# A change to a kernel

A Trainium2 kernel in raw Bass. Each change is traced through the code before it is run; then its result is given, and at the end why.

## The reference

~~~python
import numpy as np
import jax
import jax.numpy as jnp
def _softmax(x, axis=-1):
    return jax.nn.softmax(x, axis=axis)
def _gelu(x):
    return jax.nn.gelu(x, approximate=True)
def _silu(x):
    return jax.nn.silu(x)
def _sigmoid(x):
    return jax.nn.sigmoid(x)
def _layernorm(x, axis=-1, eps=1e-05):
    m = jnp.mean(x, axis=axis, keepdims=True)
    v = jnp.var(x, axis=axis, keepdims=True)
    return (x - m) / jnp.sqrt(v + eps)
def _scatter_add(tgt, idx, src, axis=0):
    return tgt.at[idx].add(src)
def _segment_sum(src, seg, n):
    return jax.ops.segment_sum(src, seg, n)
kernel_name = 'mk_adaln_d1_jaxref_r8_40161d'
def setup_inputs(seed: int=0):
    np.random.seed(seed)
    _w = jnp.asarray
    def _L0_attn_setup():
        import jax, jax.numpy as jnp
        import numpy as np
        B, L, E, H = (4, 128, 128, 16)
        D = E // H
        SPARSITY = 0.4
        NEG_INF = jnp.float32(-1e+30)
        key = jax.random.key(seed)
        ks = jax.random.split(key, 8)
        s = 0.02
        return {'hidden_states': jax.random.normal(ks[0], (B, L, E), jnp.float32), 'qkv_w': jax.random.normal(ks[1], (3 * E, E), jnp.float32) * s, 'qkv_b': jax.random.normal(ks[2], (3 * E,), jnp.float32) * s, 'r_w1': jax.random.normal(ks[3], (E // 4, E), jnp.float32) * s, 'r_b1': jax.random.normal(ks[4], (E // 4,), jnp.float32) * s, 'r_w2': jax.random.normal(ks[5], (H, E // 4), jnp.float32) * s, 'r_b2': jax.random.normal(ks[6], (H,), jnp.float32) * s}
    _L0_attn_in = _L0_attn_setup()
    def _L0_ffn_setup():
        import jax, jax.numpy as jnp
        import numpy as np
        B, T, D, E = (4, 128, 128, 8)
        HD = 4 * D
        key = jax.random.key(seed)
        k1, k2, k3, k4 = jax.random.split(key, 4)
        std = 0.5 * D ** (-0.5)
        bound = 3.0 ** 0.5 * std
        x = jax.random.normal(k1, (B, T, D), dtype=jnp.float32)
        router_w = jax.random.normal(k2, (E, D), dtype=jnp.float32) * 0.02
        expert_fc = jax.random.uniform(k3, (E, D, HD), dtype=jnp.float32, minval=-bound, maxval=bound)
        expert_proj = jax.random.normal(k4, (E, D, HD), dtype=jnp.float32) * 0.02
        return {'x': x, 'router_w': router_w, 'expert_fc': expert_fc, 'expert_proj': expert_proj}
    _L0_ffn_in = _L0_ffn_setup()
    _L0_c = _w((lambda *s: np.random.randn(*s).astype(np.float32) * 0.05)(1, 128))
    _L0_wmod = _w((lambda *s: np.random.randn(*s).astype(np.float32) * 0.05)(128, 6 * 128) * 128 ** (-0.5))
    _d = {'L0_attn_hidden_states': _L0_attn_in['hidden_states'], 'L0_attn_qkv_w': _L0_attn_in['qkv_w'], 'L0_attn_qkv_b': _L0_attn_in['qkv_b'], 'L0_attn_r_w1': _L0_attn_in['r_w1'], 'L0_attn_r_b1': _L0_attn_in['r_b1'], 'L0_attn_r_w2': _L0_attn_in['r_w2'], 'L0_attn_r_b2': _L0_attn_in['r_b2'], 'L0_ffn_router_w': _L0_ffn_in['router_w'], 'L0_ffn_expert_fc': _L0_ffn_in['expert_fc'], 'L0_ffn_expert_proj': _L0_ffn_in['expert_proj'], 'L0_c': _L0_c, 'L0_wmod': _L0_wmod}
    _x0 = _d['L0_attn_hidden_states']
    _d['L0_attn_hidden_states'] = jax.random.normal(jax.random.fold_in(jax.random.key(seed), 1), (1, 2048, 128), dtype=_x0.dtype)
    del _x0
    return _d
def reference(L0_attn_hidden_states, L0_attn_qkv_w, L0_attn_qkv_b, L0_attn_r_w1, L0_attn_r_b1, L0_attn_r_w2, L0_attn_r_b2, L0_ffn_router_w, L0_ffn_expert_fc, L0_ffn_expert_proj, L0_c, L0_wmod):
    def _L0_attn_ref(hidden_states, qkv_w, qkv_b, r_w1, r_b1, r_w2, r_b2):
        import jax, jax.numpy as jnp
        import numpy as np
        B, L, E, H = (4, 128, 128, 16)
        D = E // H
        SPARSITY = 0.4
        NEG_INF = jnp.float32(-1e+30)
        bsz, tgt_len, embed_dim = hidden_states.shape
        qkv = (hidden_states @ qkv_w.T + qkv_b).reshape(bsz, tgt_len, 3, H, D)
        qkv = jnp.transpose(qkv, (2, 0, 3, 1, 4))
        q, k, v = (qkv[0], qkv[1], qkv[2])
        h1 = jax.nn.relu(hidden_states @ r_w1.T + r_b1)
        routing_logits = jax.nn.sigmoid(h1 @ r_w2.T + r_b2)
        routing_scores = jax.nn.sigmoid(routing_logits)
        attn = jnp.einsum('bhqd,bhkd->bhqk', q, k) / jnp.sqrt(jnp.float32(D))
        k_keep = max(1, int(tgt_len * SPARSITY))
        rs_t = jnp.transpose(routing_scores, (0, 2, 1))
        _, top_idx = jax.lax.top_k(rs_t, k_keep)
        keep = jnp.zeros((bsz, H, tgt_len), dtype=bool)
        keep = keep.at[jnp.arange(bsz)[:, None, None], jnp.arange(H)[None, :, None], top_idx].set(True)
        sparse = jnp.where(keep[:, :, None, :], attn, NEG_INF)
        w = jax.nn.softmax(sparse.astype(jnp.float32), axis=-1).astype(q.dtype)
        out = jnp.einsum('bhqk,bhkd->bhqd', w, v)
        out = jnp.transpose(out, (0, 2, 1, 3)).reshape(bsz, tgt_len, embed_dim)
        return out
    def _L0_ffn_ref(x, router_w, expert_fc, expert_proj):
        import jax, jax.numpy as jnp
        import numpy as np
        B, T, D, E = (4, 128, 128, 8)
        HD = 4 * D
        logits = jnp.einsum('btd,ed->bte', x, router_w)
        probs = jax.nn.softmax(logits, axis=-1)
        expert_ids = jnp.argmax(probs, axis=-1)
        mask = jax.nn.one_hot(expert_ids, E, dtype=x.dtype)
        h = jnp.einsum('btd,edh->ebth', x, expert_fc)
        h = jnp.square(jax.nn.relu(h))
        out_e = jnp.einsum('ebth,edh->ebtd', h, expert_proj)
        output = jnp.einsum('ebtd,bte->btd', out_e, mask)
        return output
    x = L0_attn_hidden_states
    mod = (_silu(L0_c) @ L0_wmod).reshape(L0_c.shape[0], 6, 1, -1)
    sa, ca, ga, sb, cb, gb = (mod[:, 0], mod[:, 1], mod[:, 2], mod[:, 3], mod[:, 4], mod[:, 5])
    ga = (2 * (ga >= 0) - 1) * jnp.maximum(jnp.abs(ga), 0.25)
    gb = (2 * (gb >= 0) - 1) * jnp.maximum(jnp.abs(gb), 0.25)
    h = _layernorm(x, axis=-1) * (1 + ca) + sa
    x = x + ga * _L0_attn_ref(h, L0_attn_qkv_w, L0_attn_qkv_b, L0_attn_r_w1, L0_attn_r_b1, L0_attn_r_w2, L0_attn_r_b2)
    h = _layernorm(x, axis=-1) * (1 + cb) + sb
    x = x + gb * _L0_ffn_ref(h, L0_ffn_router_w, L0_ffn_expert_fc, L0_ffn_expert_proj)
    return x
_drawn_inputs = setup_inputs
def setup_inputs(seed=0):
    import zlib
    import numpy as np
    out = dict(_drawn_inputs(seed))
    spreads = {}
    factors = {'L0_attn_qkv_w': 8.0,
     'L0_attn_qkv_b': 8.0,
     'L0_attn_r_w1': 8.0,
     'L0_attn_r_b1': 8.0,
     'L0_attn_r_w2': 8.0}
    for name, (base, spread) in spreads.items():
        noise = np.random.default_rng([zlib.crc32(name.encode()), seed]).standard_normal(out[name].shape)
        drawn = base * np.exp(spread * noise) if base else spread * noise
        out[name] = jnp.asarray(drawn.astype(out[name].dtype))
    for name, factor in factors.items():
        out[name] = (out[name] * factor).astype(out[name].dtype)
    return out
~~~

## The kernel

This version passes the check below. Parts that the changes do not touch are left out, as marked.

~~~python
import itertools
from contextlib import ExitStack
import concourse.bass as bass
from concourse import mybir
P = 128
F32 = mybir.dt.float32
BF16 = mybir.dt.bfloat16
FP16 = mybir.dt.float16
I32 = mybir.dt.int32
U32 = mybir.dt.uint32
ALU = mybir.AluOpType
ACT = mybir.ActivationFunctionType
AX = mybir.AxisListType
L = 2048
E = 128
H = 16
D = E // H
KEEP = int(L * 0.4)
NT = L // P
NP = H // 2
RH = E // 4
EPS = 1e-5
REM = KEEP - 6 * P
GAP = P - REM
BLOCKS = 7
SHARED = 3
STEPS = 13
EVEN_ORDER = [0, 1, 2, 4, 5, 6, 3]
ODD_ORDER = [3, 0, 1, 2, 4, 5, 6]
STEP_BLOCK = EVEN_ORDER + ODD_ORDER[1:]
NOT_KEPT = 1023.0
PARTS = 3
KROWS = 6 * D
SROWS = KROWS + PARTS
SUNITS = 64
TURNED = [4, 5, 6, 0, 1, 2]
STEP_COLUMN = [TURNED.index(x) for x in EVEN_ORDER[:6]] + [6] + [7 + TURNED.index(x) for x in ODD_ORDER[1:]]
SCORE_COLS = [[(3 * P, 6 * P + REM), (0, 3 * P)], [(10 * P, 13 * P), (6 * P + GAP, 10 * P)]]
LEAD = 46
UNITS = list(range(SUNITS))
for after, kind in ((60, "turn_k"), (54, "turn_m_even"), (22, "turn_m_odd"), (9, "index"), (5, "turn_o")):
    UNITS.insert(after + 1, kind)
RING = 3
NE = 8
HD = 4 * E
SLOT_TILES = NT + NE
assert len(UNITS) % RING == 0
ROUNDS = 11
CHUNKS = 8
CT = L // CHUNKS
# ... lines 51 to 84 left out
def has(i, step):
    return not isinstance(i, int) or 0 <= i + step < NP
def product(engine, factor, i):
    return factor * i if isinstance(i, int) else engine.snap(factor * i)
def build(nc, x, w_q, w_kv, b_q, b_kv, w_r1, b_r1, w_r2, b_r2, c_col, wmod, w_route, w_fc, w_proj, const, out):
    _, at = constants()
    NCONST = const.shape[1]
    q_parts_dram = nc.dram_tensor("q_parts_dram", (H, PARTS, D, L), BF16, kind="Internal").ap()
    kv_dram = nc.dram_tensor("kv_dram", (L * H, 2 * D), F32, kind="Internal").ap()
    slots_dram = nc.dram_tensor("slots_dram", (SLOT_TILES * P, E), F32, kind="Internal").ap()
    y_dram = nc.dram_tensor("y_dram", (SLOT_TILES * P, E), F32, kind="Internal").ap()
    with ExitStack() as ctx:
        def sb(name, shape, dt=F32):
            return ctx.enter_context(nc.sbuf_tensor(name, shape, dt))
        def ps(name, shape, dt=F32):
            return ctx.enter_context(nc.psum_tensor(name, shape, dt))
        def sem(name):
            return ctx.enter_context(nc.semaphore(name))
        X = sb("X", [P, NT, E])
        C = sb("C", [P, NCONST])
        WQ = sb("WQ", [P, E])
        WKV = sb("WKV", [P, 2 * E])
# ... lines 107 to 109 left out
        WMOD = sb("WMOD", [P, 6 * E])
        BQ = sb("BQ", [P, 1])
        BKV = sb("BKV", [P, 2 * E])
# ... lines 113 to 127 left out
        XN = sb("XN", [P, NT, E])
        HT = sb("HT", [P, SLOT_TILES * P])
        H1 = sb("H1", [P, 512])
        R0 = sb("R0", [P, CT])
        R = sb("R", [P, CT])
        QBUF = sb("QBUF", [P, 3 * L + PARTS * L // 2])
        QF = QBUF[:, 0:L]
        QR = QBUF[:, L:3 * L].rearrange("p (a l) -> p a l", a=2)
        QP = QBUF[:, 3 * L:].bitcast(BF16).rearrange("p (a l) -> p a l", a=PARTS)
        WE = QBUF[:, 0:NE * 2 * HD].rearrange("p (n c) -> p n c", n=NE)
        KV = sb("KV", [P, NT, 2 * E])
# ... lines 139 to 144 left out
        GT = sb("GT", [P, CT])
        EQ = sb("EQ", [P, CT])
# ... lines 147 to 152 left out
        ABUF = sb("ABUF", [P, 2 * L])
        rP = sb("rP", [P, NT])
        rA = sb("rA", [P, NT])
        BP = sb("BP", [P, 2, 2, NT * BLOCKS], FP16)
# ... lines 157 to 160 left out
        G = sb("G", [P, 2, STEPS, 2 * D])
        KR = sb("KR", [P, 2, 2, STEPS, D])
        KS = sb("KS", [P, 2, STEPS, 64], BF16)
        RS = sb("RS", [P, 2, P], BF16)
        VS = sb("VS", [P, 2, STEPS, 32])
        KTM = sb("KTM", [P, 2, STEPS * P], BF16)
        KTE = sb("KTE", [P, 2, STEPS * P], BF16)
        QSM = sb("QSM", [P, 2, L], BF16)
        QSE = sb("QSE", [P, 2, L], BF16)
        identb = sb("identb", [P, P], BF16)
        MXU = sb("MXU", [P, 2, SUNITS])
        NM = sb("NM", [P, 3, 2 * NT])
        SM = sb("SM", [P, 2, PARTS, NT], BF16)
        MT = sb("MT", [PARTS * NT, 2, P], BF16)
        PR = sb("PR", [P, 2, L])
# ... lines 176 to 179 left out
        OS = sb("OS", [P, 512])
        REC = sb("REC", [P, 4, 4, 2])
        AT = sb("AT", [P, NT, E])
# ... lines 183 to 187 left out
        WROUTE = sb("WROUTE", [P, NE])
# ... lines 189 to 191 left out
        LM = sb("LM", [P, 4, NT])
        LE = KTM[:, 0, 0:2 * 6 * P].bitcast(F32).rearrange("p (a c) -> p a c", a=6)
        OH = sb("OH", [P, NE, NT])
        OHB = sb("OHB", [P, NE * NT], BF16)
        TOT = sb("TOT", [P, NE, NT])
        CUM = sb("CUM", [P, 1 + NE * NT])
        EN = sb("EN", [P, 6, NE])
        ENI = sb("ENI", [P, 2, NE], I32)
        SLB = sb("SLB", [P, NE, NT])
        SLC = sb("SLC", [P, NE, NT])
        slotF = sb("slotF", [P, NT])
        slot = sb("slot", [P, NT], I32)
        TE = KTM[:, 1, 0:2 * SLOT_TILES * NE].bitcast(F32).rearrange("p (s e) -> p s e", e=NE)
        TEF = sb("TEF", [P, SLOT_TILES])
        TEI = sb("TEI", [P, SLOT_TILES], I32)
# ... lines 207 to 209 left out
        WB = QSM[:, :, :].bitcast(F32)
        RELU = QSE[:, :, :].bitcast(F32)
        RL, R2 = RELU[:, 0, :].rearrange("p (a c) -> p a c", a=2), RELU[:, 1, :].rearrange("p (a c) -> p a c", a=2)
        WFC, WPROJ = WB[:, :, 0:HD], WB[:, :, HD:]
        YG = XN[:, :, :]
        HS = KV[:, :, :].rearrange("p t c -> p (t c)")[:, 0:SLOT_TILES * P].rearrange("p (t e) -> p t e", e=E)
        H2T = AT[:, :, :].rearrange("p t e -> p (t e)")
        YS = PR[:, :, :].rearrange("p a c -> p (a c)")[:, 0:SLOT_TILES * P].rearrange("p (t e) -> p t e", e=E)
        ST = ps("ST", [P, 2, 1024])
        SC = ps("SC", [P, RING, 512])
        OP = ps("OP", [P, 512])
        MP, MI = SC[:, 1, :], SC[:, 2, :]
        def bank(pos):
            return SC[:, pos % RING, :]
        def bank16(pos):
            return SC[:, pos % RING, :].bitcast(BF16)
        def cc(name):
            a, b = at[name]
            return C[:, a:b]
        ident, same_head, before = cc("ident"), cc("same_head"), cc("before")
# ... lines 230 to 271 left out
        v_ready = sem("v_ready")
# ... lines 273 to 303 left out
        exp_done = sem("exp_done")
        pv_done = sem("pv_done")
        o_copied = sem("o_copied")
# ... lines 307 to 349 left out
        LEAD_UNITS = list(range(36)) + ["turn_m_even"] + list(range(36, LEAD))
        KT1_POS = len(LEAD_UNITS) % RING
        @block.sync
        def _(sp):
# ... lines 354 to 363 left out
            for part in range(PARTS):
                sp.dma_start(q_parts_dram[:, part, :, :], QP[:, part, :]).then_inc(qparts_out, 16)
            sp.wait_ge(kv_biased, NT // 2)
            sp.dma_start(kv_t, KV[:, :, :]).then_inc(kv_out, 16)
            sp.wait_ge(qparts_out, 16 * PARTS)
            sp.wait_ge(init_pool, 5)
            def load_q(dst, i, par, loaded):
                for e in range(2):
                    src = q_parts_dram[bass.ds(2 * i + e, 1), :, :, :].rearrange("h a d l -> (h a d) l")
                    for row, n in ((0, 3), (3, 2), (5, 1)):
                        sp.dma_start(dst[64 * e + D * row:64 * e + D * (row + n), par, :],
                                     src[0:D * n, :]).then_inc(loaded, 16)
            def m_rows(i, par, e):
                sp.wait_ge([mt_even, mt_odd][e], i + 1)
                dst = QSE[64 * e + KROWS:64 * e + SROWS, par, :].rearrange("a (t q) -> a t q", q=P)
                sp.dma_start(dst, MT[:, e, :]).then_inc([mrow_even, mrow_odd][e], 16)
            def feed(i, b):
                if has(i, 1):
                    if has(i, -1):
                        sp.wait_ge(st_filled, 2 * STEPS * i)
                    load_q(QSE, i + 1, 1 - b, [qse_even, qse_odd][1 - b])
                m_rows(i, b, 1)
                if has(i, 2):
                    sp.wait_ge(s_filled, SUNITS * (i + 1))
                    load_q(QSM, i + 2, b, [qsm_even, qsm_odd][b])
                if has(i, 1):
                    m_rows(i + 1, 1 - b, 0)
# ... lines 391 to 416 left out
        def _(pool):
# ... lines 418 to 421 left out
            pool.wait_ge(pool_step, next_step())
            nc.gpsimd.memset(VS[:, :, :, :], 0.0).then_inc(pool_step, 1)
            pool.wait_ge(pool_step, next_step())
            nc.gpsimd.memset(RS[:, :, :], 0.0).then_inc(init_pool, 1)
# ... lines 426 to 439 left out
            for b in range(2):
# ... lines 441 to 443 left out
                pool.wait_ge(pool_step, next_step())
                nc.gpsimd.memset(VS[:, b, 0:6, D:D + 1], 1.0).then_inc(pool_step, 1)
                pool.wait_ge(pool_step, next_step())
                nc.gpsimd.memset(VS[:, b, 7:13, 16 + D:16 + D + 1], 1.0).then_inc(pool_step, 1)
                pool.wait_ge(pool_step, next_step())
                nc.gpsimd.tensor_copy(VS[0:64, b, 6, D:D + 1], holds[0:64, :]).then_inc(pool_step, 1)
                pool.wait_ge(pool_step, next_step())
                nc.gpsimd.tensor_copy(VS[64:128, b, 6, 16 + D:16 + D + 1], holds[64:128, :]).then_inc(pool_step, 1)
                pool.wait_ge(pool_step, next_step())
            pool.wait_ge(w_in, 16 * 9)
            def add_bias(n):
                pool.wait_ge(kv_ready, n + 1)
                kv2 = KV[:, 2 * n:2 * n + 2, :]
                nc.gpsimd.tensor_tensor(kv2, kv2, BKV[:, :].rearrange("p (a c) -> p a c", a=1).to_broadcast([P, 2, 2 * E]),
                                        ALU.add).then_inc(kv_biased, 1)
# ... lines 459 to 468 left out
            def onehot(i, b):
                pool.wait_ge(idx_mm, i - 1)
                pool.wait_ge(prep_ready, i)
                pool.sem_inc(paced, 1)
                nc.gpsimd.tensor_copy(rP[:, :], rF[:, :, bass.ds(2 * i, 1)].rearrange("p t a -> p (t a)"))\
                    .then_inc(places_taken, 1)
                pool.wait_ge(places_taken, i - 1)
                pool.sem_inc(paced, 1)
                for t in range(NT):
                    last = nc.gpsimd.tensor_scalar(A1[:, b, 0, t, :], place16[:, :], rP[:, t:t + 1], None, ALU.is_equal)
                last.then_inc(onehot_ready, 1)
            def gathers(i, b):
                pool.wait_ge(idx_ready, i + 1)
                if has(i, -1):
                    pool.wait_ge(v_ready, i)
                    pool.sem_inc(paced, 1)
                for s in range(STEPS):
                    pool.indirect_dma_start(
                        G[:, b, s, :], None, kv_dram, bass.IndirectOffsetOnAxis(ap=idx[:, b, s:s + 1].bitcast(U32), axis=0),
                        bounds_check=L * H - 1, oob_is_err=False).then_inc(gathered, 16)
            def prep(i, b):
                pool.wait_ge(gathered, 16 * STEPS * (i + 1))
                pool.sem_inc(paced, 1)
                k = G[:, b, :, 0:D]
# ... lines 493 to 495 left out
                def rep(ap, n):
                    return ap.rearrange("p s (a d) -> p s a d", a=1).to_broadcast([P, STEPS, n, D])
                def stack(c, n):
                    return KS[:, b, :, D * c:D * (c + n)].rearrange("p s (a d) -> p s a d", a=n)
# ... lines 500 to 519 left out
            def prep_v(i, b):
                pool.wait_ge(prep_ready, i + 1)
                if has(i, -2):
                    pool.wait_ge(pv_done, STEPS * (i - 1))
                    pool.sem_inc(paced, 1)
                nc.gpsimd.tensor_copy(VS[:, b, 0:6, 0:D], G[:, b, 0:6, D:2 * D]).then_inc(v_step, 1)
                pool.wait_ge(v_step, 3 * i + 1)
                pool.sem_inc(paced, 1)
                nc.gpsimd.tensor_copy(VS[:, b, 7:13, 16:16 + D], G[:, b, 7:13, D:2 * D]).then_inc(v_step, 1)
                pool.wait_ge(v_step, 3 * i + 2)
                pool.sem_inc(paced, 1)
                nc.gpsimd.tensor_copy(VS[0:64, b, 6, 0:D], G[0:64, b, 6, D:2 * D]).then_inc(v_step, 1)
                pool.wait_ge(v_step, 3 * i + 3)
                pool.sem_inc(paced, 1)
                nc.gpsimd.tensor_copy(VS[64:128, b, 6, 16:16 + D], G[64:128, b, 6, D:2 * D])\
                    .then_inc(v_ready, 1)
            gathers(0, 0)
            prep(0, 0)
# ... lines 538 to 542 left out
            def prepare(i, b):
                gathers(i, b)
                prep(i, b)
                if has(i, 1):
                    onehot(i + 1, 1 - b)
                prep_v(i, b)
# ... lines 549 to 564 left out
            def take_fc(n, b):
                e = pool.value_load(TEI[0:1, bass.ds(n, 1)], min_val=0, max_val=NE - 1)
                if not isinstance(n, int):
                    pool.wait_ge(up_done, n - 1)
                    pool.sem_inc(paced, 1)
                nc.gpsimd.tensor_copy(WFC[:, b, :], WE[:, bass.ds(e, 1), 0:HD].rearrange("p a c -> p (a c)"))\
                    .then_inc(fc_ready, 1)
# ... lines 572 to 585 left out
        def _(act):
# ... lines 587 to 621 left out
            for n in range(NT // 2):
                act.wait_ge(kv_done, n + 1)
                nc.scalar.activation(KV[:, 2 * n:2 * n + 2, :].rearrange("p t c -> p (t c)"),
                                     [OP[:, :], MI][n % 2], ACT.Copy).then_inc(kv_ready, 1)
                if n == 2:
                    act.wait_ge(qpart_p, 1)
# ... lines 628 to 630 left out
            def copy_kt(i, b, pos):
                act.wait_ge(ktr_done, i + 1)
                nc.scalar.activation(KTM[64:128, b, 6 * P:13 * P], bank16(pos)[64:128, 0:7 * P], ACT.Copy)\
                    .then_inc(kt_odd, 1)
            def copy_o(i):
                act.wait_ge(pv_done, STEPS * (i + 1))
                if has(i, -1):
                    act.wait_ge(otr_done, i)
                nc.scalar.activation(OS[:, :], OP[:, :], ACT.Copy).then_inc(o_copied, 1)
            KT_STEP = UNITS.index("turn_k") * STEPS // len(UNITS)
            def take_columns(i, b):
                act.wait_ge(onehot_odd, i)
                act.wait_ge(idx_mm, i - 1)
                nc.scalar.activation(rA[:, :], rF[:, :, bass.ds(2 * i + 1, 1)].rearrange("p t a -> p (t a)"), ACT.Copy)\
                    .then_inc(rA_ready, 1)
                nc.scalar.activation(BP[:, b, :, :], B1[:, bass.ds(2 * i, 2), :, :].rearrange("p e t c -> p e (t c)"),
                                     ACT.Copy).then_inc(bp_ready, 1)
                act.wait_ge(rA_ready, i - 1)
            def distances(i, b, t):
                places = rA[:, t:t + 1] if has(i, -2) else rF[:, t, 2 * i + 1:2 * i + 2]
                nc.scalar.activation(apart[:, t, :], place16[:, :], ACT.Abs, scale=-1.0, bias=places)\
                    .then_inc(apart_ready, 1)
            def onehot_of_distances(i, b):
                act.wait_ge(apart_ready, NT * (i + 1))
                if has(i, -2):
                    act.wait_ge(idx_mm, i - 1)
                nc.scalar.activation(A1[:, b, 1, :, :], apart[:, :, :], ACT.Relu, scale=-1.0, bias=ones[:, 0:1])\
                    .then_inc(onehot_odd, 1)
# ... lines 659 to 672 left out
            def weights(i, b):
                steps_before, halves_before = product(act, STEPS, i), product(act, 2 * STEPS, i)
                for s in range(STEPS):
                    for half in range(2):
                        act.wait_ge(st_filled, halves_before + 2 * s + half + 1)
                        if has(i, -1) or s >= 2:
                            act.wait_ge(pv_done, steps_before + s - 1)
                        nc.scalar.activation(PR[:, (b + s) % 2, 1024 * half:1024 * half + 1024], ST[:, half, :], ACT.Exp,
                                             scale=float(D) ** -0.5).then_inc(exp_done, 1)
                    if s == 0 and has(i, -1):
                        copy_o(i - 1)
# ... lines 684 to 700 left out
            def turned2(g):
                act.wait_ge(xt2_done, g + 1)
                nc.scalar.activation(H2T[:, 512 * g:512 * g + 512], ST[:, g // 2, 512 * (g % 2):512 * (g % 2) + 512],
                                     ACT.Identity, bias=mod_col[:, 3:4], scale=one_cb[:, 0:1])\
                    .then_inc(h2_ready, 1)
# ... lines 706 to 720 left out
            def relu(n, b):
                act.wait_ge(up_done, n + 1)
                if not isinstance(n, int) or n >= 2:
                    act.wait_ge(sq_done, n - 1)
                nc.scalar.activation(RL[:, b, :], SC[:, b, :], ACT.Relu).then_inc(relu_done, 1)
            def y_out_of_psum(n, b):
                act.wait_ge(down_done, n + 1)
                nc.scalar.activation(YS[:, bass.ds(n, 1), :].rearrange("p a e -> p (a e)"), ST[:, b, 0:E], ACT.Copy)\
                    .then_inc(y_ready, 1)
# ... lines 730 to 739 left out
        def _(dve):
# ... lines 741 to 746 left out
            def statistics(g):
                dve.wait_ge(x_in[g], 16)
                for t in range(4 * g, 4 * g + 4):
                    v.bn_stats(stats[:, t, :], X[:, t, :]).then_inc(stats_ready, 1)
                for t in range(4 * g, 4 * g + 4):
                    dve.wait_ge(stats_ready, 8 * g + t - 4 * g + 1)
                    v.bn_aggr(mv[:, t, :], stats[:, t, :]).then_inc(stats_ready, 1)
            def normalize1(g):
                dve.wait_ge(std_ready, g + 1)
                v.reciprocal(rstd[:, 4 * g:4 * g + 4], std[:, 4 * g:4 * g + 4]).then_inc(dve_step, 1)
                dve.wait_ge(dve_step, next_step())
                for t in range(4 * g, 4 * g + 4):
                    v.tensor_scalar(XN[:, t, :], X[:, t, :], mv[:, t, 0:1], rstd[:, t:t + 1], ALU.subtract,
                                    ALU.mult).then_inc(xn_ready, 1)
# ... lines 761 to 771 left out
            dve.wait_ge(mod_done, 1)
            v.tensor_copy(mod_col[:, :], OP[:, 0:6]).then_inc(mod_ready, 1)
            dve.wait_ge(mod_ready, 1)
            v.tensor_scalar(one_ca[:, :], mod_col[:, 1:2], 1.0, None, ALU.add).then_inc(mod_ready, 1)
# ... lines 776 to 819 left out
            T = cand[:, ROUNDS, 0:1]
# ... lines 821 to 864 left out
            def index(i, b, pos):
                dve.wait_ge(idx_mm, i + 1)
                if has(i, -2):
                    dve.wait_ge(gathered, 16 * STEPS * (i - 1))
                v.scalar_tensor_tensor(idx[:, b, :], bank(pos)[:, 0:STEPS], float(H),
                                       row_add[:, bass.ds(STEPS * i, STEPS)],
                                       ALU.mult, ALU.add).then_inc(idx_ready, 1)
            def maximum(b, u, pos, units_before):
                e, half = u // 32, u % 2
                a, z = SCORE_COLS[e][half]
                dve.wait_ge(s_filled, units_before + u + 1)
                v.tensor_reduce(MXU[:, b, u:u + 1], bank(pos)[:, 0:z - a], AX.X, ALU.max)\
                    .then_inc(s_reduced, 1)
            def split_max(i, b, e):
                k = 5 * (2 * i + e)
                dve.wait_ge(s_reduced, SUNITS * i + 32 * (e + 1))
                v.tensor_reduce(NM[:, 0, 0:NT], MXU[:, b, 32 * e:32 * e + 32].rearrange("p (n two) -> p n two", two=2),
                                AX.X, ALU.max, negate=True).then_inc(m_chain, 1)
                dve.wait_ge(m_chain, k + 1)
                if has(i, -1):
                    dve.wait_ge([mtr_even, mtr_odd][e], i)
                for part in range(PARTS - 1):
                    v.tensor_copy(SM[:, e, part, :], NM[:, part, 0:NT]).then_inc(m_chain, 1)
                    dve.wait_ge(m_chain, k + 2 * part + 2)
                    v.tensor_tensor(NM[:, part + 1, 0:NT], NM[:, part, 0:NT], SM[:, e, part, :], ALU.subtract)\
                        .then_inc(m_chain, 1)
                    dve.wait_ge(m_chain, k + 2 * part + 3)
                v.tensor_copy(SM[:, e, 2, :], NM[:, 2, 0:NT]).then_inc([m_split_even, m_split_odd][e], 1)
            def copy_mt(i, e, pos):
                dve.wait_ge([mtr_even, mtr_odd][e], i + 1)
                if has(i, -1):
                    dve.wait_ge([mrow_even, mrow_odd][e], 16 * i)
                v.tensor_copy(MT[:, e, :], bank16(pos)[0:PARTS * NT, 0:P]).then_inc([mt_even, mt_odd][e], 1)
            def copy_kt(i, b, pos):
                dve.wait_ge(ktr_done, i + 1)
                v.tensor_copy(KTM[0:64, b, 0:7 * P], bank16(pos)[0:64, 0:7 * P]).then_inc(kt_even, 1)
            def copy_kte(i, b):
                dve.wait_ge(kt_odd, i + 1)
                dve.wait_ge(kt_even, i + 1)
                if has(i, -2):
                    dve.wait_ge(st_filled, 2 * STEPS * (i - 1))
                v.tensor_copy(KTE[:, b, :], KTM[:, b, :]).then_inc(kte_ready, 1)
            def normalize(i, pos):
                dve.wait_ge(otr_done, i + 1)
                t = bank(pos).rearrange("p (b g c) -> p b g c", b=4, g=4)
                if has(i, -1):
                    dve.wait_ge(o_norm, 2 * i)
                v.reciprocal(REC[:, :, :, :], t[:, :, :, D::16]).then_inc(rec_ready, 1)
                dve.wait_ge(rec_ready, i + 1)
                for e in range(2):
                    dst = AT[:, :, bass.ds(2 * D * i + D * e, D)].rearrange("p (g b) d -> p b g d", g=4)
                    v.tensor_tensor(dst, t[:, :, :, 16 * e:16 * e + D],
                                    REC[:, :, :, e:e + 1].to_broadcast([P, 4, 4, D]), ALU.mult)\
                        .then_inc(o_norm, 1)
            def onehot(i, b):
                for t in range(NT):
                    last = v.tensor_scalar(A1[:, b, 0, t, :], place16[:, :], rF[:, t, 2 * i:2 * i + 1], None,
                                           ALU.is_equal)
                last.then_inc(onehot_ready, 1)
            def columns(h0, h1):
                for h in range(h0, h1):
                    e = h % 2
                    v.tensor_tensor(B0[:, h, :, :], aF[:, :, h:h + 1].to_broadcast([P, NT, BLOCKS]),
                                    blocks[:, BLOCKS * e:BLOCKS * (e + 1)].rearrange("p (a n) -> p a n", a=1)
                                    .to_broadcast([P, NT, BLOCKS]), ALU.is_equal).then_inc(b_parts, 1)
                dve.wait_ge(b_parts, h1)
                last = v.tensor_tensor(B1[:, h0:h1, :, :], B0[:, h0:h1, :, :],
                                       token.rearrange("p (a t b) -> p a t b", a=1, b=1)
                                       .to_broadcast([P, h1 - h0, NT, BLOCKS]), ALU.mult)
                last.then_inc(onehot_ready, 1)
# ... lines 935 to 951 left out
            def pair(i, b):
                units = product(dve, SUNITS, i)
                last_pair = not has(i, 1)
                for pos, kind in enumerate(UNITS):
                    if kind == "turn_o":
                        if has(i, -1):
                            normalize(i - 1, pos)
                    elif kind == "index":
                        if has(i, 2):
                            index(i + 2, b, pos)
                    elif kind == "turn_m_odd":
                        copy_mt(i, 1, pos)
                        if not last_pair:
                            copy_kte(i + 1, 1 - b)
                    elif kind == "turn_m_even":
                        if not last_pair:
                            copy_mt(i + 1, 0, pos)
                    elif kind == "turn_k":
                        if has(i, 2):
                            copy_kt(i + 2, b, pos)
                    else:
                        u = LEAD + kind
                        if u < SUNITS:
                            maximum(b, u, pos, units)
                            if u == SUNITS - 1:
                                split_max(i, b, 1)
                        elif not last_pair:
                            maximum(1 - b, u - SUNITS, pos, units + SUNITS)
                            if u - SUNITS == 31:
                                split_max(i + 1, 1 - b, 0)
# ... lines 982 to 989 left out
            def residual_and_stats(g):
                dve.wait_ge(gated, g + 1)
                v.tensor_tensor(X2[:, 4 * g:4 * g + 4, :], GAT[:, 4 * g:4 * g + 4, :], X[:, 4 * g:4 * g + 4, :],
                                ALU.add).then_inc(x2_ready, 1)
                dve.wait_ge(x2_ready, g + 1)
                for t in range(4 * g, 4 * g + 4):
                    v.bn_stats(stats[:, t, :], X2[:, t, :]).then_inc(stats2_ready, 1)
                for t in range(4 * g, 4 * g + 4):
                    dve.wait_ge(stats2_ready, 8 * g + t - 4 * g + 1)
                    v.bn_aggr(mv[:, t, :], stats[:, t, :]).then_inc(stats2_ready, 1)
            def normalize2(g):
                dve.wait_ge(std2_ready, g + 1)
                v.reciprocal(rstd[:, 4 * g:4 * g + 4], std[:, 4 * g:4 * g + 4]).then_inc(tail_step, 1)
                dve.wait_ge(tail_step, next_tail())
                for t in range(4 * g, 4 * g + 4):
                    v.tensor_scalar(XN2[:, t, :], X2[:, t, :], mv[:, t, 0:1], rstd[:, t:t + 1], ALU.subtract,
                                    ALU.mult).then_inc(xn2_ready, 1)
# ... lines 1007 to 1012 left out
            def te(ap):
                return ap.rearrange("p (t e) -> p t e", e=NE)
            def bc(ap):
                return ap.rearrange("p (t a) -> p t a", a=1).to_broadcast([P, NT, NE])
            LG = OP[:, 0:NT * NE]
# ... lines 1018 to 1041 left out
            RANK = OP[:, 0:P]
            v.tensor_copy(TOT[:, :, :].rearrange("p e t -> p (e t)"), OP[:, P:2 * P]).then_inc(tail_step, 1)
            dve.wait_ge(tail_step, next_tail())
            v.tensor_tensor_scan(CUM[:, 1:], ones[:, 0:NE * NT], TOT[:, :, :].rearrange("p e t -> p (e t)"), 0.0,
# ... lines 1046 to 1088 left out
            def expert_of(n):
                return dve.value_load(TEI[0:1, bass.ds(n, 1)], min_val=0, max_val=NE - 1)
            def take_proj(n, b, e):
                if not isinstance(n, int) or n >= 2:
                    dve.wait_ge(down_done, n - 1)
                v.tensor_copy(WPROJ[:, b, :], WE[:, bass.ds(e, 1), HD:].rearrange("p a c -> p (a c)"))\
                    .then_inc(proj_ready, 1)
            def square(n, b):
                dve.wait_ge(relu_done, n + 1)
                if not isinstance(n, int) or n >= 2:
                    dve.wait_ge(down_done, n - 1)
                v.tensor_tensor(R2[:, b, :], RL[:, b, :], RL[:, b, :], ALU.mult).then_inc(sq_done, 1)
# ... lines 1101 to 1118 left out
        def _(pe):
# ... lines 1120 to 1122 left out
            for c in range(6):
                last = mm(OP[:, c:c + 1], WMOD[:, P * c:P * c + P], silu[:, :], start=True, stop=True)
            for a, c in ((0, 2), (1, 5)):
                last = mm(OP[:, P + P * a:2 * P + P * a], silu_b[:, :], WMOD[:, P * c:P * c + P], start=True, stop=True)
            last.then_inc(mod_done, 1)
            for g in range(4):
# ... lines 1129 to 1134 left out
            for j in range(4):
                pe.wait_ge(ht_ready, j + 1)
                last = mm(SC[32 * j:32 * j + RH, 0, :], WR1[:, :], HT[:, 512 * j:512 * j + 512], start=True, stop=True)
            last.then_inc(h1_done, 1)
            pe.wait_ge(wr2_in, 8)
            pe.wait_ge(h1_ready, 1)
            mm(SC[:, 1, 0:CT], WR2[:, 0, :], H1[:, 0:CT], start=True, stop=False)
            mm(SC[:, 1, 0:CT], WR2[:, 1, :], H1[:, CT:2 * CT], start=False, stop=True).then_inc(logit_done, 1)
            pe.wait_ge(gate_ready, 1)
            def q_chunk(g):
                mm(ST[:, g // 2, 512 * (g % 2):512 * (g % 2) + 512], WQ[:, :], HT[:, 512 * g:512 * g + 512],
                   start=True, stop=True).then_inc(q_done, 1)
            def kv(n):
                if n >= 2:
                    pe.wait_ge(kv_ready, n - 1)
                to = [OP[:, :], MI][n % 2]
                for t in range(2):
                    last = mm(to[:, 2 * E * t:2 * E * t + 2 * E], HT[:, P * (2 * n + t):P * (2 * n + t) + P], WKV[:, :],
                              start=True, stop=True)
                last.then_inc(kv_done, 1)
            pe.wait_ge(score0, 2)
            for r in range(ROUNDS):
                pe.wait_ge(search_dve, 3 * (r + 1))
                mm(SC[:, r % 2, 0:3], same_head, cnt[:, r, :], start=True, stop=True).then_inc(search_pe, 1)
                if r < 4:
                    q_chunk(r)
                else:
                    kv(r - 4)
            pe.wait_ge(sel_pe, 2)
            mm(MP[:, 0:2], before, tot[:, :], start=True, stop=True)
            mm(MP[:, 2:4], same_head, tot[:, :], start=True, stop=True).then_inc(pos_done, 1)
            kv(NT // 2 - 1)
            pe.wait_ge(pos_ready, 1)
# ... lines 1168 to 1170 left out
            def index_mm(i, b, pos):
                pe.wait_ge(onehot_ready, i + 3 if has(i, -1) else 2)
                pe.wait_ge(onehot_odd, i + 1)
                if has(i, -2):
                    pe.wait_ge(bp_ready, i - 1)
                for e in range(2):
                    for t in range(NT):
                        cols = BP[:, b, e, BLOCKS * t:BLOCKS * (t + 1)] if has(i, -2) else B1[:, 2 * i + e, t, :]
                        last = mm(bank(pos)[:, 6 * e:6 * e + BLOCKS], A1[:, b, e, t, :], cols,
                                  start=(e == 0 and t == 0), stop=(e == 1 and t == NT - 1), skip_group_check=True)
                last.then_inc(idx_mm, 1)
            def turn_k(i, b, pos):
                pe.wait_ge(prep_ready, i + 1)
                pe.sem_inc(turning, 1)
                for s in range(STEPS):
                    col = STEP_COLUMN[s]
                    if s <= 6:
                        o = bank16(pos)[0:64, P * col:P * col + P]
                        last = nc.tensor.transpose(o, RS[:, b, 0:64] if s == 6 else KS[:, b, s, :], identb[:, :])
                    if s >= 6:
                        o = bank16(pos)[64:128, P * (col - 6):P * (col - 6) + P]
                        last = nc.tensor.transpose(o, RS[:, b, 64:128] if s == 6 else KS[:, b, s, :], identb[:, :])
                last.then_inc(ktr_done, 1)
            def turn_m(i, e, pos):
                pe.wait_ge([m_split_even, m_split_odd][e], i + 1)
                pe.sem_inc(turning, 1)
                nc.tensor.transpose(bank16(pos)[0:PARTS * NT, 0:P], SM[:, e, :, :].rearrange("p a t -> p (a t)"),
                                    identb[:, :]).then_inc([mtr_even, mtr_odd][e], 1)
            def turn_o(i, pos):
                pe.wait_ge(o_copied, i + 1)
                for q in range(4):
                    last = nc.tensor.transpose(bank(pos)[:, P * q:P * q + P], OS[:, P * q:P * q + P], ident)
                last.then_inc(otr_done, 1)
            def score_tile(i, b, u, pos):
                e, qt, half = u // 32, u % 32 // 2, u % 2
                a, z = SCORE_COLS[e][half]
                mm(bank(pos)[:, 0:z - a], QSM[:, b, P * qt:P * qt + P], KTM[:, b, a:z],
                   start=True, stop=True).then_inc(s_filled, 1)
            def free_bank(i, pos, units):
                while True:
                    pos -= RING
                    if pos < 0:
                        i, pos, units = i - 1, pos + len(UNITS), units - SUNITS
                    kind = UNITS[pos]
                    if isinstance(i, int) and i < 0:
                        pe.wait_ge(s_reduced, LEAD - len(UNITS) + pos + 1)
                    elif done(i, kind) or (kind == "turn_o" and not has(i, -1)):
                        continue
                    elif kind == "turn_o":
                        pe.wait_ge(o_norm, 2 * i)
                    elif kind == "index":
                        pe.wait_ge(idx_ready, i + 3)
                    elif kind == "turn_k":
                        pe.wait_ge(kt_odd, i + 3)
                        pe.wait_ge(kt_even, i + 3)
                    elif kind == "turn_m_odd":
                        pe.wait_ge(mt_odd, i + 1)
                    elif kind == "turn_m_even":
                        pe.wait_ge(mt_even, i + 2)
                    else:
                        pe.wait_ge(s_reduced, units + LEAD + kind + 1)
                    return
            def scores(i, b, s, c, halves_before):
                half = c // 2
                n = halves_before + 2 * s + half
                if (has(i, -1) or s >= 1) and c % 2 == 0:
                    pe.wait_ge(exp_done, n - 1)
                col = STEP_COLUMN[s]
                rows = 64 + KROWS if s < 6 else P
                last = mm(ST[:, half, 512 * (c % 2):512 * (c % 2) + 512], KTE[0:rows, b, P * col:P * col + P],
                          QSE[0:rows, b, 512 * c:512 * c + 512], start=True, stop=True)
                if c % 2:
                    last.then_inc(st_filled, 1)
            def weigh_v(i, b, s, halves_before):
                pe.wait_ge(exp_done, halves_before + 2 * s + 2)
                if s == 0:
                    pe.wait_ge(v_ready, i + 1)
                    if has(i, -1):
                        pe.wait_ge(o_copied, i)
                for g in range(4):
                    last = mm(OP[32 * g:32 * g + 32, :], VS[:, b, s, :], PR[:, (b + s) % 2, 512 * g:512 * g + 512],
                              start=(s == 0), stop=(s == STEPS - 1))
                last.then_inc(pv_done, 1)
            def done(i, kind):
                if kind in ("index", "turn_k"):
                    return not has(i, 2)
                if kind == "turn_m_odd" or kind == "turn_o":
                    return False
                return not has(i, 1) and (kind == "turn_m_even" or LEAD + kind >= SUNITS)
            def unit(i, b, pos, units):
                kind = UNITS[pos]
                last_pair = not has(i, 1)
                if done(i, kind):
                    return
                free_bank(i, pos, units)
                if kind == "turn_o":
                    if has(i, -1):
                        turn_o(i - 1, pos)
                elif kind == "index":
                    if has(i, 2):
                        index_mm(i + 2, b, pos)
                elif kind == "turn_k":
                    if has(i, 2):
                        turn_k(i + 2, b, pos)
                elif kind == "turn_m_odd":
                    turn_m(i, 1, pos)
                elif kind == "turn_m_even":
                    if not last_pair:
                        turn_m(i + 1, 0, pos)
                else:
                    u = LEAD + kind
                    if u < SUNITS:
                        score_tile(i, b, u, pos)
                    elif not last_pair:
                        if u == SUNITS:
                            pe.wait_ge([qsm_even, qsm_odd][1 - b], 48 * (i + b) + 96)
                            pe.wait_ge(kt_odd, i + 2)
                            pe.wait_ge(kt_even, i + 2)
                        score_tile(i + 1, 1 - b, u - SUNITS, pos)
# ... lines 1290 to 1292 left out
            pe.wait_ge(kv_ready, NT // 2)
            pe.wait_ge(init_dve, 1)
            turn_k(0, 0, 2)
            pe.wait_ge(kt_odd, 1)
            pe.wait_ge(kt_even, 1)
            pe.wait_ge(idx_ready, 2)
            pe.wait_ge(qsm_even, 16 * 6)
            for n, kind in enumerate(LEAD_UNITS):
                if n >= RING:
                    before_it = LEAD_UNITS[n - RING]
                    if before_it == "turn_m_even":
                        pe.wait_ge(mt_even, 1)
                    else:
                        pe.wait_ge(s_reduced, before_it + 1)
                if kind == "turn_m_even":
                    turn_m(0, 0, n)
                else:
                    score_tile(0, 0, kind, n)
            pe.wait_ge(s_reduced, LEAD)
            turn_k(1, 1, KT1_POS)
            pe.wait_ge(kt_odd, 2)
            pe.wait_ge(kt_even, 2)
            def pair(i, b):
                units, halves_before = product(pe, SUNITS, i), product(pe, 2 * STEPS, i)
                pe.wait_ge(kte_ready, i + 1)
                pe.wait_ge([qse_even, qse_odd][b], 48 * (i - b) + 96)
                pe.wait_ge(mrow_even, 16 * (i + 1))
                if not has(i, -1):
                    pe.wait_ge(init_dve, 1)
                at_unit = 0
                for s in range(STEPS):
                    if s == 6:
                        pe.wait_ge(mrow_odd, 16 * (i + 1))
                    pieces = [("scores", c) for c in range(4)] + ([("weigh", s - 1)] if s else [])
                    upto = len(UNITS) * (s + 1) // STEPS
                    n_units = upto - at_unit
                    for n, (piece, arg) in enumerate(pieces):
                        if piece == "scores":
                            scores(i, b, s, arg, halves_before)
                        else:
                            weigh_v(i, b, arg, halves_before)
                        stop = upto if n == len(pieces) - 1 else at_unit + 1
                        while at_unit < stop:
                            unit(i, b, at_unit, units)
                            at_unit += 1
                weigh_v(i, b, STEPS - 1, halves_before)
            pair(0, 0)
            with pe.Fori(1, NP - 4, 2) as i:
                pair(i, 1)
                pair(i + 1, 0)
            for i in range(NP - 3, NP):
                pair(i, i % 2)
            pe.wait_ge(s_reduced, SUNITS * NP)
            pe.wait_ge(o_norm, 2 * (NP - 1))
            pe.wait_ge(mt_odd, NP)
            turn_o(NP - 1, 0)
            for g in range(4):
                for t in range(4 * g, 4 * g + 4):
                    pe.wait_ge(xn2_ready, t + 1)
                    c0 = 512 * (g % 2) + P * (t % 4)
                    last = nc.tensor.transpose(ST[:, g // 2, c0:c0 + P], XN2[:, t, :], ident)
                last.then_inc(xt2_done, 1)
            for t in range(NT):
                pe.wait_ge(h2_ready, t // 4 + 1)
                last = mm(OP[:, NE * t:NE * t + NE], H2T[:, P * t:P * t + P], WROUTE[:, :], start=True, stop=True)
            last.then_inc(route_done, 1)
            pe.wait_ge(oh_ready, 1)
            mm(OP[:, 0:P], lowerb[:, :], OHB[:, :], start=True, stop=True)
            mm(OP[:, P:2 * P], onesb[:, :], OHB[:, :], start=True, stop=True).then_inc(rank_done, 1)
            pe.wait_ge(slots_in, 16)
            for q in range((SLOT_TILES + 3) // 4):
                if q >= 2:
                    pe.wait_ge(hst_ready, q - 1)
                for t in range(4 * q, min(4 * q + 4, SLOT_TILES)):
                    c0 = P * (t % 4)
                    last = nc.tensor.transpose(ST[:, q % 2, c0:c0 + P], HS[:, t, :], ident)
                last.then_inc(hst_done, 1)
            pe.wait_ge(hst_ready, (SLOT_TILES + 3) // 4)
            def up(n, b):
                pe.wait_ge(fc_ready, n + 1)
                if not isinstance(n, int) or n >= 2:
                    pe.wait_ge(relu_done, n - 1)
                for c in range(4):
                    last = mm(SC[:, b, P * c:P * c + P], WFC[:, b, P * c:P * c + P], HT[:, bass.ds(n * P, P)],
                              start=True, stop=True)
                last.then_inc(up_done, 1)
            def down(n, b):
                pe.wait_ge(proj_ready, n + 1)
                pe.wait_ge(sq_done, n + 1)
                if not isinstance(n, int) or n >= 2:
                    pe.wait_ge(y_ready, n - 1)
                for c in range(4):
                    last = mm(ST[:, b, 0:E], R2[:, b, P * c:P * c + P], WPROJ[:, b, P * c:P * c + P],
                              start=(c == 0), stop=(c == 3))
                last.then_inc(down_done, 1)
# ... lines 1388 to 1397 left out
def kernel(**inputs):
# ... lines 1399 to 1405 left out
    arrays = {
# ... lines 1407 to 1410 left out
        "b_kv": np.tile(b[1:].transpose(1, 0, 2).reshape(1, 2 * E), (P, 1)),
        "w_r1": g["L0_attn_r_w1"].T,
        "b_r1": np.tile(g["L0_attn_r_b1"], 4).reshape(P, 1),
        "w_r2": np.tile(g["L0_attn_r_w2"].T, (4, 1)),
        "b_r2": np.tile(g["L0_attn_r_b2"], CHUNKS).reshape(P, 1),
# ... lines 1416 to 1425 left out
    args = [nc.dram_tensor(k, a.shape, mybir.dt.from_np(a.dtype), kind="ExternalInput").ap() for k, a in arrays.items()]
    args.append(nc.dram_tensor("out_0", (1, L, E), F32, kind="ExternalOutput").ap())
# ... lines 1428 to 1431 left out
~~~

## The check

Each version is built for the chip and then run in the instruction-level simulator with its race detector on. The run must end, and the outputs must be finite and agree with the reference within bounds. A version can fail by a data race, a semaphore race, a deadlock, NaN or inf, wrong values, a read of memory that it has not written, or a refusal by the build. The simulator fills memory that was never written with NaN and refuses most reads of bytes that still belong to an earlier tile.

## Change 1, to the kernel above

~~~diff
--- before.py
+++ after.py
@@ -1241,16 +1241,20 @@
                           QSE[0:rows, b, 512 * c:512 * c + 512], start=True, stop=True)
                 if c % 2:
                     last.then_inc(st_filled, 1)
-            def weigh_v(i, b, s, halves_before):
-                pe.wait_ge(exp_done, halves_before + 2 * s + 2)
-                if s == 0:
-                    pe.wait_ge(v_ready, i + 1)
-                    if has(i, -1):
-                        pe.wait_ge(o_copied, i)
+            def weigh_v(i, b, s, halves_before, part):
+                if part == 0:
+                    pe.wait_ge(exp_done, halves_before + 2 * s + 2)
+                    if s == 0:
+                        pe.wait_ge(v_ready, i + 1)
+                        if has(i, -1):
+                            pe.wait_ge(o_copied, i)
                 for g in range(4):
-                    last = mm(OP[32 * g:32 * g + 32, :], VS[:, b, s, :], PR[:, (b + s) % 2, 512 * g:512 * g + 512],
-                              start=(s == 0), stop=(s == STEPS - 1))
-                last.then_inc(pv_done, 1)
+                    c0 = 256 * part
+                    last = mm(OP[32 * g:32 * g + 32, c0:c0 + 256], VS[:, b, s, :],
+                              PR[:, (b + s) % 2, 512 * g + c0:512 * g + c0 + 256], start=(s == 0), stop=(s == STEPS - 1),
+                              skip_group_check=True)
+                if part == 1:
+                    last.then_inc(pv_done, 1)
             def done(i, kind):
                 if kind in ("index", "turn_k"):
                     return not has(i, 2)
@@ -1323,19 +1327,17 @@
                 for s in range(STEPS):
                     if s == 6:
                         pe.wait_ge(mrow_odd, 16 * (i + 1))
-                    pieces = [("scores", c) for c in range(4)] + ([("weigh", s - 1)] if s else [])
-                    upto = len(UNITS) * (s + 1) // STEPS
-                    n_units = upto - at_unit
+                    pieces = [("scores", c) for c in range(4)] + [("weigh", part) for part in range(2)]
                     for n, (piece, arg) in enumerate(pieces):
                         if piece == "scores":
                             scores(i, b, s, arg, halves_before)
-                        else:
-                            weigh_v(i, b, arg, halves_before)
-                        stop = upto if n == len(pieces) - 1 else at_unit + 1
-                        while at_unit < stop:
+                        elif s > 0:
+                            weigh_v(i, b, s - 1, halves_before, arg)
+                        while at_unit * STEPS * len(pieces) < len(UNITS) * (s * len(pieces) + n + 1):
                             unit(i, b, at_unit, units)
                             at_unit += 1
-                weigh_v(i, b, STEPS - 1, halves_before)
+                for part in range(2):
+                    weigh_v(i, b, STEPS - 1, halves_before, part)
             pair(0, 0)
             with pe.Fori(1, NP - 4, 2) as i:
                 pair(i, 1)
~~~

### Trace

1. The diff, hunk by hunk.
 - Hunk 1 alters `weigh_v`: a new argument `part`. The waits on `exp_done`, `v_ready` and `o_copied` sit under `part == 0`. Each part issues four matmuls of 256 columns into `OP[32g:32g+32, c0:c0+256]` from `VS[:, b, s, :]` and `PR`, with `start=(s == 0)` and `skip_group_check=True`. `pv_done` rises only after part 1.
 - Hunk 2 alters `pair` on the tensor engine: six pieces per step (four scores, two weigh parts), a new test for when to issue a unit, and the final `weigh_v` called for both parts. It touches the order of units against scores on banks `SC`, `ST` and `OP`.

2. Shapes and coverage. Part 0 has c0 = 0, part 1 has c0 = 256. For g = 3, part 1 reads `PR[:, ., 1792:2048]`, the last columns of the 2048. Each g writes its 32 partitions, columns 0-255 and then 256-511. `OP` is `[P, 512]` fp32, 2048 bytes, exactly one bank. Stationary `VS[:, b, s, :]` is 128 x 32, moving is 128 x 256, both as F32. Legal, and every column is covered once per step.

3. Waits and counts. Is part 1 protected without its own wait? It comes after part 0 on the same engine, and the wait `exp_done >= halves_before + 2*s + 2` covers both halves of `PR[:, (b+s) % 2]`. `pv_done` rises once per step, still 13 per pair, so `pv_done >= STEPS*(i+1)` in `copy_o` keeps its meaning. The Trainium skill's page "TensorE: Matmul & The Clock Gate" says MATMULs complete in program order, so the increment on part 1's last matmul covers part 0. `PR` is rewritten by exp of step s+2 only after `pv_done >= steps_before + s + 1`, which counts the part-1 read of step s. No race here.

4. Number of units. `UNITS` holds 64 + 5 = 69. The test is `at_unit * 78 < 69 * (6*s + n + 1)`. First slot (s=0, n=0): 0 < 69 issues unit 0; then 78 < 69 is false. Slot n=1: 78 < 138 issues unit 1. At s=0, n=5: 414 is the bound, 5*78 = 390 passes, 6*78 = 468 does not, so units 0-5 are out after step 0 (five before). Last slot: the bound is 69*78, so unit 68 is out by then and 69 does not go out. Each unit is issued exactly once and the index never leaves the list.

5. Can the new places deadlock? The final positions are turn_o 6, index 11, turn_m_odd 25, turn_m_even 58, turn_k 65.
 - turn_o: the first slot number above 6*78/69 = 6.78 is 7, which is s=1, n=0. It waits `o_copied >= i`, which the scalar engine gives after both exps of s=0; those need the scores of s=0 and `pv_done` of the previous pair, both already issued. The wait closes.
 - turn_m_odd: slot 29, s=4, n=4, before `mrow_odd` is awaited at s=6. The wait closes.
 - turn_k: slot 74, s=12, n=1. Its bank is taken again by unit 68 at slot 77, s=12, n=4, where all scores of s=12 have been issued; exp of s=12 needs `pv_done` through step 10, given in s=11. A scalar-engine copy before or just after those exps can therefore be reached.
 - index: slot 13, s=2, n=0, after score c=0 only; before, it came after c=1 of that step. It waits on `onehot_odd`, whose place in `weights` is partly left out. Where the scalar engine issues that operation is unseen, so no cycle can be claimed.

6. Accumulation in `OP`. The old code had one `start=True` matmul per quadrant at s=0, covering all 512 columns. Now there are two in each quadrant. Does the second harm the first? The skill's page "PSUM — Partial Sum Buffer" states that a `first_mm` matmul clears the written bits of the whole 2 KiB bank on the quadrants it touches, whichever columns it writes, leaving the data. By hand for g = 0:
 - s=0 part 0, start: bits of the bank in partitions 0-31 cleared, columns 0-255 written, their bits set.
 - s=0 part 1, start: all bits of the same bank and quadrant cleared, those of columns 0-255 included; columns 256-511 written, bits set only there.
 - s=1 part 0, no start: bits of columns 0-255 are clear, so the matmul overwrites. The product of step 0 is lost; the bits are set again.
 - s=1 part 1, no start: bits of 256-511 are set, so it adds correctly.
 - s=2 to s=12: both parts add.
 The same happens for g = 1, 2, 3 in quadrants 32, 64 and 96.

7. Could something between the parts restore the bits? Pieces and units in between write `ST` (scores) and `SC` (`bank(pos)`), never `OP`. At s=0 of the step loop neither weigh part runs because of `elif s > 0`; step 0's two parts run at s=1, pieces 4 and 5, and step 1's at s=2. Nothing else in the pair writes `OP`. `index_mm` by contrast starts only once, with `start=(e == 0 and t == 0)`, for its two column ranges in one bank, which agrees with this bank-wide clearing. `skip_group_check=True` skips the group check, so a refusal there is not to be expected; it does not change the flags.

8. Size of the loss. Step 0 is block `EVEN_ORDER[0] = 0`, with `VS[:, b, 0:6, D:D+1]` set to 1.0, so it carries 128 kept keys of the even head, numerator and denominator. `KEEP = int(2048*0.4) = 819`, so 128 of 819 keys vanish for query columns 0-255 of every 512, half the queries, in all eight even heads. The denominator remains the positive sum of steps 1-6, so `v.reciprocal` gives finite values. The attention result is a softmax over 691 keys in place of 819. With q, k and v weights scaled by 8 the softmax is not flat, and v is of order one, so the output shifts clearly; `ga` has magnitude at least 0.25, and the changed x feeds an argmax over experts. This exceeds an ordinary bound. The rows for the odd head stay right: step 0's block has zeros in its columns 16 onward from the memset, so nothing is lost there.

9. Other failure kinds. No new reader or engine touches `OP`: `copy_o` still waits for the full pair, and part 0 of the next pair's step 0 still waits `o_copied >= i`. The overwritten cells were written before, so no unwritten read arises. All values are finite.

10. Weighing. The certain fault on every schedule is the second `start=True` in the same bank and quadrant at s=0, which makes step 1 overwrite step 0 in columns 0-255. It raises no error and shows at the final comparison. The only earlier failure conceivable is a hang at the index unit's slightly earlier place, which no printed line supports. The forecast is finite but wrong values.

Verdict before the run: it gives wrong values (chance of passing: 4 in 100).

### Result

The version produced NaN or inf.

~~~text
NonfiniteError: REC has 8 nonfinite elements, 0.048828125%
~~~

## Trying a fix

Step 6 found the fault: part 1's `start=(s == 0)` makes step 1 overwrite step 0 in columns 0-255. `REC` inverts those shortened denominators; its 8 nonfinite elements likely stand where the surviving sum is zero. Each quadrant needs one start, in part 0.

~~~diff
--- before.py
+++ after.py
@@ -1252,5 +1252,6 @@
                     c0 = 256 * part
                     last = mm(OP[32 * g:32 * g + 32, c0:c0 + 256], VS[:, b, s, :],
-                              PR[:, (b + s) % 2, 512 * g + c0:512 * g + c0 + 256], start=(s == 0), stop=(s == STEPS - 1),
+                              PR[:, (b + s) % 2, 512 * g + c0:512 * g + c0 + 256],
+                              start=(s == 0 and part == 0), stop=(s == STEPS - 1),
                               skip_group_check=True)
                 if part == 1:
~~~

Part 0 clears the bits of the whole bank in each quadrant, so part 1 of step 0 finds clear bits in columns 256-511 and overwrites the old pair's data; from step 1 both halves add. `index_mm` already relies on this. The counts stay as they were. What remains is a hang in a later pair, where the index unit runs slightly earlier against left-out scalar engine lines, or another source of the nonfinite values. Both seem less likely than a pass. Chance of passing: 85 in 100.

The patched version passed the check.

The pass confirms that one start per quadrant clears the failure, and that the index unit's earlier place, together with the left-out scalar engine lines, does not hang here. It does not show which values made `REC` nonfinite. The patch cures the fault, adds no wait, and gives up neither the two parts nor the new unit order. No other printed place needs mending. The patched version was not run on a chip.

## Why change 1 failed

Each half's step-0 matmul restarted the accumulation, and both halves share one bank and quadrant. The Trainium skill's page on PSUM decides it: on trn2 a `first_mm` matmul clears the written bits of the whole 2 KiB bank in its quadrants, whichever columns it writes. Before the change one 512-column matmul per quadrant carried the start, so no later start could clear a live sum.

How the loss became nonfinite is less certain. The subtracted maximum still covers block 0, so if a query's best key lay there and every other `ACT.Exp` underflowed, the denominator would be zero. That link is unproven: rough arithmetic from the inputs gives scores a spread of about 3.3, which makes such a gap improbable.

A chip would lose step 0 in columns 0-255 too, by the page's measured rule, without an error (not run).

The trace in hindsight. Step 6 found the fault, but step 8 went wrong: "The denominator remains the positive sum of steps 1-6, so `v.reciprocal` gives finite values." It took positive terms to be representable. `maximum` and `split_max` form the maximum over all kept columns, block 0 included, while the surviving terms exclude block 0. Removing the block that may hold the maximum also removes the guarantee of one term near 1. That much is printed, and should have left inf open beside wrong values, though it does not settle the size of the gap. Step 9's "All values are finite" repeats the error, and step 10's claim that the fault "shows at the final comparison" falls with it, as does its forecast of "finite but wrong values": the check stopped at `REC`. The slot counts of steps 4 and 5 stand. The index unit's earlier place, left open in step 5, is also in the patched version, which passed.

To carry over. When one PSUM accumulation is split by columns within a bank and quadrant, check that the first matmul issued there carries `start` (or, on trn2, that the region was zeroed and no matmul carries it), and that no later `start` comes while a sum there still has matmuls to add. If softmax terms are lost after the maximum was taken over them, treat a zero denominator as possible until the score range rules it out.
